# A change to a kernel

A Trainium2 kernel in raw Bass. Each change is traced through the code before it is run; then its result is given, and at the end why.

## The inputs

From the reference program:

~~~python
kernel_name = 'mk_gnn_ffn_d2_gnn_r8_7cca6f'
~~~

The reference program's inputs, by name, type and shape:

~~~text
x: float32 [1250, 1024]
src: int32 [21250]
dst: int32 [21250]
L0_gnn_W1: float32 [1024, 512]
L0_gnn_b1: float32 [512]
L0_gnn_Wg: float32 [4, 1024, 1]
L0_gnn_bg: float32 [4, 1]
L0_ffn_W: float32 [1024, 1024]
L0_ffn_Wp: float32 [256, 1024]
L0_ffn_bp: float32 [256]
L0_ffn_sim: float32 [256, 4]
L0_ffn_temp: float32 [1]
L0_ffn_Wd0: float32 [1, 1024]
L0_ffn_Wu0: float32 [1024, 1]
L0_ffn_Wd1: float32 [2, 1024]
L0_ffn_Wu1: float32 [1024, 2]
L0_ffn_Wd2: float32 [4, 1024]
L0_ffn_Wu2: float32 [1024, 4]
L0_ffn_Wd3: float32 [8, 1024]
L0_ffn_Wu3: float32 [1024, 8]
L1_gnn_W_self0: float32 [1024, 1024]
L1_gnn_W_neigh0: float32 [1024, 1024]
L1_gnn_b0: float32 [1024]
L1_gnn_W_self1: float32 [1024, 1024]
L1_gnn_W_neigh1: float32 [1024, 1024]
L1_gnn_b1: float32 [1024]
L1_ffn_router_w: float32 [8, 1024]
L1_ffn_w1: float32 [8, 1024, 512]
L1_ffn_b1: float32 [8, 512]
L1_ffn_w2: float32 [8, 512, 1024]
L1_ffn_b2: float32 [8, 1024]
~~~

## The kernel

This version passes the check below. Parts that the changes do not touch are left out, as marked.

~~~python
from contextlib import ExitStack, contextmanager
import concourse.bass as bass
from concourse import mybir
from concourse.alu_op_type import AluOpType as ALU
ACT = mybir.ActivationFunctionType
F32, F16, I32 = mybir.dt.float32, mybir.dt.float16, mybir.dt.int32
AX_X = mybir.AxisListType.X
NODES, D = 1250, 1024
NT, TP = 10, 128
NP = NT * TP
CC = 512
assert NP >= NODES + 2
P = 128
# ... lines 14 to 16 left out
EDGES, EP = 21250, 125
NCH = EDGES // EP
assert NCH * EP == EDGES
WIN = 50
NWIN = NODES // WIN
OHR = 2
GC = 5
NGR = NCH // GC
assert NGR * GC == NCH
HALF = 5 * TP
PROJ = 256
RANKS = (1, 2, 4, 8)
NR = sum(RANKS)
NE = 8
CAP = max(1, int(NODES * 2.0 / NE) + 1)
SLOT = -(-CAP // 3)
GS = 1024.0
EPS = 1e-5
SA, SW = 16.0, 256.0
UNSCALE = 1.0 / (SA * SW)
class Steps:
    def __init__(self, eng, sem):
        self.eng, self.sem, self.at, self.local = eng, sem, 0, 0
    def link(self, ins):
        ins.then_inc(self.sem, 1)
        self.at, self.local = self.at + 1, self.local + 1
        self.eng.wait_ge(self.sem, self.at)
    @contextmanager
    def loop(self, start, end, per):
        before, outer = self.at, self.local
        with self.eng.Fori(start, end) as i:
            self.at, self.local = before + (i - start) * per, 0
            yield i
            assert self.local == per, (self.local, per)
        self.at, self.local = before + (end - start) * per, outer + (end - start) * per
def tile_of(t, i):
    if isinstance(i, int):
        return t[:, i]
    v = t[:, bass.ds(i, 1)]
    names = "abc"[: len(v.shape) - 2]
    return v.rearrange(f"p o {' '.join(names)} -> p (o {names[0]}) {' '.join(names[1:])}" if names else "p o -> p o")
STEP = 3
CUTS = 2 ** STEP - 1
BITS = 30
LINKS = 14
PACK = 64
# ... lines 63 to 68 stand in the diff
    with loop(0, NT // 2 - 1, per) as r:
        stats(r + 1), tr(r, 1), ln(r + 1, 0), work(r, 0)
        tr(r + 1, 0), ln(r + 1, 1), work(r, 1)
    tr(NT // 2 - 1, 1), work(NT // 2 - 1, 0), work(NT // 2 - 1, 1)
def staged_late(loop, stats, tr, ln, steps, per=0):
    last = NT // 2 - 1
    def work(i, j, first=False):
        for step, lag in steps:
            if lag == 0:
                step(i, j)
            elif lag == -2:
                if not (isinstance(i, int) and i == last):
                    step(i + 1, j)
            elif not first:
                step(*((i, 0) if j == 1 else (i - 1, 1)))
    stats(0), ln(0, 0), ln(0, 1), tr(0, 0)
    stats(1), tr(0, 1), ln(1, 0), work(0, 0, True)
    with loop(0, last - 1, per) as r:
        tr(r + 1, 0), ln(r + 1, 1), work(r, 1)
        stats(r + 2), tr(r + 1, 1), ln(r + 2, 0), work(r + 1, 0)
    tr(last, 0), ln(last, 1), work(last - 1, 1)
    tr(last, 1), work(last, 0)
    work(last, 1)
    for step, lag in steps:
        if lag == 1:
            step(last, 1)
def chained(loop, steps, per=0, early=None):
    def at(i, j, t=None):
        for step, lag in steps:
            if t is None or 0 <= t - lag < NT:
                step(*((i, j) if lag == 0 else (i - 1, j) if lag == 2 else (i, 0) if j == 1 else (i - 1, 1)))
    at(0, 0, 0), at(0, 1, 1)
    if early:
        early()
    with loop(1, NT // 2, per) as r:
        at(r, 0), at(r, 1)
    at(NT // 2, 0, NT), at(NT // 2, 1, NT + 1)
def flow(loop, load, store, again):
    load(1, 0), load(1, 1), load(2, 0), store(0, 0)
    with loop(0, 2) as r:
        load(r + 2, 1), store(r, 1), again(r + 1, 0)
        load(r + 3, 0), store(r + 1, 0), again(r + 1, 1)
    load(4, 1), store(2, 1), again(3, 0)
    for i in (3, 4):
        store(i, 0), again(i, 1), store(i, 1)
        if i == 3:
# ... lines 115 to 119 left out
        load(r + 3, 1), store(r + 1, 0), again(r + 1, 1)
    store(2, 1), again(3, 0), store(3, 0), again(3, 1), store(3, 1), again(4, 0), ahead()
    store(4, 0), again(4, 1), store(4, 1)
def trailing(loop, work, tr, per=0):
    work(0, 0)
    with loop(0, NT // 2 - 1, per) as r:
        work(r, 1), tr(r, 0)
        work(r + 1, 0), tr(r, 1)
    work(NT // 2 - 1, 1), tr(NT // 2 - 1, 0), tr(NT // 2 - 1, 1)
def over_experts(loop, first, body, last, per=0):
    first()
    with loop(0, 2, per) as r:
        body(r, 0, 2)
        body(r, 1, 2)
    body(2, 0, 2)
    body(2, 1, 1)
    body(3, 0, 0)
    last(3, 1)
def after(i, j):
    return (i, 1) if j == 0 else (i + 1, 0)
def none(*_):
    pass
def build(nc, a):
    with ExitStack() as ctx:
        group = [ctx]
        def sb(name, shape, dt):
            return group[-1].enter_context(nc.sbuf_tensor(name, shape, dt))
        def sem(name):
            return ctx.enter_context(nc.semaphore(name))
        def sem2(name):
            return [sem(f"{name}{j}") for j in range(2)]
        def dram(name, shape, dt):
            return nc.dram_tensor(name, shape, dt).ap()
        x1_d = dram("x1_d", (NP, H), F32)
        xg_d = dram("xg_d", (NP, H), F32)
        out_d = nc.dram_tensor("out", (NP, D), F32, kind="ExternalOutput").ap()
        x2_d = dram("x2_d", (NP, D), F32)
        self_d = dram("self_d", (NP, D), F32)
        h_d = dram("h_d", (NP, 2 * D), F16)
        ps = ctx.enter_context(nc.psum_tensor("ps", [P, 8, 512], F32))
        def bank16(b):
            return ps[:, b, :].bitcast(F16)
        adj = sb("adj", [TP, NT, NP], F16)
        dinv_row = sb("dinv_row", [P, NP], F32)
        ident = sb("ident", [P, P], F32)
# ... lines 165 to 171 stand in the diff
        place = sb("place", [TP, NT, 2, 8], F32)
        tot = sb("tot", [TP, NT, 8], F32)
        posn = sb("posn", [TP, NT, 8], F32)
        sidx = sb("sidx", [SLOT, 2, 3], I32)
        thr = sb("thr", [TP, 5, 8], I32)
        nd = sb("nd", [TP, 3, 8], F32)
        bits = sb("bits", [TP, CUTS, 8], I32)
        low_bit = sb("low_bit", [TP, 8], I32)
        tri16 = sb("tri16", [TP, P], F16)
        tokg = sb("tokg", [TP, NT, 8, 4], F16)
        iota3 = sb("iota3", [TP, 3 * SLOT], F16)
        pads = sb("pads", [SLOT, 3], F32)
        eb1 = sb("eb1", [P, 8, 4], F32)
        lst = sb("lst", [SLOT, 2, 3, 4], F32)
        idx = sb("idx", [SLOT, 2, 3], I32)
        gate = sb("gate", [SLOT, 2, 3], F32)
        sgate = sb("sgate", [SLOT, 2, 3], F32)
        live = sb("live", [TP, 2], F32)
        pidx = sb("pidx", [P, 1], F32)
        bstat = sb("bstat", [TP, 2, 2, 6], F32)
        mv = sb("mv", [TP, 2, 2], F32)
        lnv = sb("lnv", [TP, 5, 2], F32)
        wa = sb("wa", [P, 2, KT, 1024], F16)
        gAL = ctx.enter_context(ExitStack())
        group.append(gAL)
        w1 = wa[:, 0, :, :].rearrange("p (s k) n -> p s (k n)", s=2).rearrange("p s (k n) -> p s k n", n=H)
        w1t = wa[:, 1, :, :].rearrange("p k n -> p (k n)").bitcast(F32).rearrange("p (k n) -> p k n", n=D)
# ... lines 199 to 205 stand in the diff
        bg = sb("bg", [TP, HOPS], F32)
        wg = sb("wg", [P, 4, 8], F32)
        mi = sb("mi", [P, 16], F32)
        gA = ExitStack()
        group.append(gA)
        w1f = sb("w1f", [P, 2, KT // 2, H], F32)
        b1 = sb("b1", [TP, H], F32)
        b1col = sb("b1col", [P, 4], F32)
        bw = sb("bw", [TP, 8], F32)
        v1 = sb("v1", [P, KT, 8], F32)
        v1s = sb("v1s", [P, KT, 16], F16)
        oh_x = sb("oh_x", [P, NGR, GC, P], F16)
        oh_s = oh_x[0:EP]
        xt = oh_x[:].rearrange("p g c n -> p (g c n)")[:, 0:2 * NT * D].bitcast(F32).rearrange("p (t n) -> p t n", n=D)
        dist = sb("dist", [EP, 2, GC, P], F16)
        bstat_a = sb("bstat_a", [TP, NT, 2, 6], F32)
        mv_a = sb("mv_a", [TP, NT, 2], F32)
        lnv_a = sb("lnv_a", [TP, 5, NT], F32)
        y = sb("y", [TP, 2, D], F32)
        yh = sb("yh", [TP, 2, D], F16)
        yl = sb("yl", [TP, 2, D], F16)
        yT = sb("yT", [P, 2, 2, KT, P], F16)
        pt = sb("pt", [TP, 2, 16], F32)
        src_i = sb("src_i", [EP, NCH], I32)
        dst_i = sb("dst_i", [EP, NCH], I32)
        rng_i = sb("rng_i", [NGR, GC * EP], I32)
        rng = w1f[0:NGR, 0].rearrange("p k n -> p (k n)")[:, 0:GC * EP]
        src_f = sb("src_f", [EP, NCH], F32)
        dst_f = sb("dst_f", [EP, NCH], F32)
        shi = sb("shi", [EP, NCH], F32)
        shw = sb("shw", [EP, NCH], F32)
        slo = sb("slo", [EP, NGR, GC], F32)
        code = sb("code", [EP, 2, NGR, GC], F32)
        ctmp = sb("ctmp", [EP, 2, NCH], F32)
        wneg = sb("wneg", [EP, 2], F32)
        io_i = sb("io_i", [P, 512], I32)
        iota128 = sb("iota128", [EP, P], F16)
        iotaw = sb("iotaw", [EP, NT * WIN], F16)
        winlo = sb("winlo", [P, NWIN], F32)
        winneg = sb("winneg", [P, NWIN], F32)
        grid = sb("grid", [P, 1], F32)
        cmm = sb("cmm", [NGR, 2], F32)
        wtmp = sb("wtmp", [NGR, 2, NWIN], F32)
        cand = sb("cand", [NGR, P], F32)
        rmin = sb("rmin", [P, 1], F32)
        rrow = sb("rrow", [1, P], F32)
        lohi_f = sb("lohi_f", [1, 2, NWIN], F32)
        lohi = sb("lohi", [1, NWIN], I32)
        oh_d = sb("oh_d", [EP, OHR, GC, NT * WIN], F16)
        zero16 = sb("zero16", [EP, NT * WIN], F16)
        dcol = sb("dcol", [TP, NT], F32)
        gA.close()
# ... lines 258 to 264 stand in the diff
        acur = sb("acur", [TP, NT], F32)
        bcur = sb("bcur", [TP, NT], F32)
        gp2 = gp[:].rearrange("p a b t n -> p a (b t) n")
        hopd = hop[:].rearrange("p a t h (d n) -> p a t (h d) n", n=P)
        th = sb("th", [TP, 2, HALF], F32)
        hm = sb("hm", [TP, 2, HALF], F32)
        xh = [gp[:, part, HOPS % 2].rearrange("p t n -> p (t n)").bitcast(F32).rearrange("p (t n) -> p t n", n=H)
              for part in range(2)]
        gL.close()
        group.pop()
        gAL.close()
        group.pop()
        gBE = ctx.enter_context(ExitStack())
        group.append(gBE)
        wb = sb("wb", [P, 2, KT, 1024], F16)
        gBC = ExitStack()
        group.append(gBC)
        tb = sb("tb", [P, 2, KT, NT, P], F16)
        cx = sb("cx", [P, 2, D], F32)
        cy = sb("cy", [TP, 1, D], F32)
        cr = sb("cr", [TP, 2, D], F32)
        bias = sb("bias", [TP, D], F32)
        btT = tb[:].rearrange("p a k t n -> p (a k t n)")[:, 0:4 * KT * P].rearrange("p (j a k n) -> p j a k n", j=2, a=2, n=P)
        wpf = tb[:].rearrange("p a k t n -> p (a k t n)")[:, 2 * 4 * KT * P:2 * 4 * KT * P + 2 * KT * (PROJ + NR)].bitcast(
            F32).rearrange("p (k n) -> p k n", k=KT)
        gB = ExitStack()
        group.append(gB)
        byh = sb("byh", [TP, 2, D], F16)
        byl = sb("byl", [TP, 2, D], F16)
        wp = sb("wp", [P, 2, KT, PROJ + NR], F16)
        bp = sb("bp", [TP, PROJ], F32)
        simn = sb("simn", [TP, 4, PROJ], F32)
        junk = sb("junk", [TP, PROJ], F32)
        q = sb("q", [TP, PROJ], F32)
        wu = sb("wu", [48, D], F32)
        wus = sb("wus", [48, D], F16)
        wul = sb("wul", [48, D], F16)
        masku = sb("masku", [48, 4], F32)
        zcat = sb("zcat", [TP, 2, 48], F16)
        zT = sb("zT", [48, P], F16)
        zr = sb("zr", [TP, 2, 16], F32)
        sml = sb("sml", [TP, 48], F32)
        sm4 = sb("sm4", [TP, 8, 4], F32)
        first4 = sb("first4", [TP, 4], F32)
        gB.close()
        group.pop()
# ... lines 311 to 355 left out
        class LN:
            def __init__(self, n, dmas=1, x=0, stats=0, ln=0, turns=0):
                self.dmas = dmas
                self.x0, self.r, self.n, self.m = x, stats, ln, turns
                self.mm, self.out = sem(f"s_{n}_mm"), sem(f"s_{n}_out")
# ... lines 361 to 372 left out
        s_dl, s_dex, s_sc, s_dc, s_rw, s_cm, s_cnt = (sem("s_" + n) for n in ("dl", "dex", "sc", "dc", "rw", "cm", "cnt"))
# ... lines 374 to 376 left out
        s_etr, s_eev, s_f1, s_f2, s_gelu, s_ehi, s_elo = (sem("s_" + n) for n in ("etr", "eev", "f1", "f2", "gelu", "ehi", "elo"))
        s_y, s_yg, s_scat, s_scd, s_wld, s_whi, s_wlo, s_b2 = (
            sem("s_y"), sem("s_yg"), sem("s_scat"), sem("s_scd"), sem2("s_wld"), sem("s_whi"), sem("s_wlo"), sem2("s_b2"))
        s_bc, s_bcc, s_wp, s_wpf, s_wf, s_ws0, s_wn0, s_ws1, s_wn1 = (sem("s_" + n) for n in ("bc", "bcc", "wp", "wpf", "wf", "ws0", "wn0", "ws1", "wn1"))
        s_pj, s_pjf, s_ss, s_nrm, s_lg, s_ex, s_zc, s_zt, s_ztc, s_bout = (
            sem("s_" + n) for n in ("pj", "pjf", "ss", "nrm", "lg", "ex", "zc", "zt", "ztc", "bout"))
# ... lines 383 to 385 left out
        s_edges, s_slo, s_ohs, s_cand, s_candT, s_rmin, s_row, s_lohi = (
            sem("s_" + n) for n in ("edges", "slo", "ohs", "cand", "candT", "rmin", "row", "lohi"))
        s_ohd, s_gfree, s_win, s_winev = sem("s_ohd"), sem("s_gfree"), sem("s_win"), sem("s_winev")
        s_deg, s_degi, s_dct, s_dis0, s_dis = (sem("s_" + n) for n in ("deg", "degi", "dct", "dis0", "dis"))
        s_hopz, s_gp, s_a, s_abc, s_arow = (sem("s_" + n) for n in ("hopz", "gp", "a", "abc", "arow"))
        s_gp0, s_prow, s_cols = sem("s_gp0"), sem("s_prow"), sem("s_cols")
        s_th, s_hm, s_hhi, s_hlo, s_half, s_gev, s_pmm, s_ghi = (
            sem("s_" + n) for n in ("th", "hm", "hhi", "hlo", "half", "gev", "pmm", "ghi"))
# ... lines 394 to 438 left out
        def transposes(pe, L, i, j, hi, lo):
# ... lines 440 to 442 left out
            for part, y_ in enumerate((hi, lo)):
                for k in range(KT):
                    ins = pe.transpose(bank16(part)[:, k * P:k * P + TP], y_[:, k * P:(k + 1) * P],
                                       ident16[0:TP, 0:TP])
            ins.then_inc(L.tr, 1)
        def evacuate(eng, copy, L, i, j, part, dst):
            t = 2 * i + j
            eng.wait_ge(L.tr, L.m + t + 1)
            copy(dst, bank16(part).rearrange("p (k n) -> p k n", n=P)[:, :, 0:TP]).then_inc(L.ev, 1)
        def group_range(eng, regs, w):
            both = eng.value_load(lohi[0:1, bass.ds(w, 1)], min_val=1, max_val=PACK * NGR)
            first, after_last = regs
            eng.reg_mov(first, both // PACK)
            eng.reg_mov(after_last, both % PACK)
            return eng.snap(first, min_val=0, max_val=NGR - 1), eng.snap(after_last, min_val=1, max_val=NGR)
        block = ctx.enter_context(nc.Block())
        @block.gpsimd
        def _(g):
            step = Steps(g, s_pool)
            link = step.link
            g.memset(one32[:], 1.0)
            g.memset(ones16[:], 1.0)
            g.memset(zero16[:], 0.0)
            g.memset(adj[:, :, NODES:NP], 0.0)
            g.memset(yT[:], 0.0)
            link(g.memset(ident[:], 0.0))
            link(g.affine_select(out=ident[:], in_=ident[:], compare_op=ALU.not_equal, fill=1.0, base=0,
                                 pattern=[[-1, P]], channel_multiplier=1))
            link(g.tensor_copy(ident16[:], ident[:]))
            link(g.iota(io_i[0:EP, 0:P], [[1, P]], base=0, channel_multiplier=0))
            link(g.tensor_copy(iota128[:], io_i[0:EP, 0:P]))
            link(g.iota(io_i[0:EP, 0:NT * WIN], [[CW, NT], [1, WIN]], base=1, channel_multiplier=0))
            link(g.tensor_copy(iotaw[:], io_i[0:EP, 0:NT * WIN]))
            link(g.iota(io_i[:, 0:NWIN], [[WIN, NWIN]], base=0, channel_multiplier=0))
            link(g.tensor_copy(winlo[:], io_i[:, 0:NWIN]))
            link(g.tensor_scalar(winneg[:], winlo[:], -1.0, None, ALU.mult))
            link(g.iota(io_i[:, 0:1], [[1, 1]], base=0, channel_multiplier=1))
            link(g.tensor_copy(pidx[:], io_i[:, 0:1]))
            link(g.tensor_copy(grid[:], pidx[:]))
            link(g.iota(io_i[0:TP, 0:NT], [[TP, NT]], base=0, channel_multiplier=1))
            for e in range(NE):
                ins = g.tensor_copy(tokg[:, :, e, 0], io_i[0:TP, 0:NT])
            link(ins)
            for c in range(3):
                link(g.iota(io_i[0:TP, 0:SLOT], [[1, SLOT]], base=c * SLOT + 1, channel_multiplier=0))
                link(g.tensor_copy(iota3[:, c * SLOT:(c + 1) * SLOT], io_i[0:TP, 0:SLOT]))
            g.memset(iota3[:, CAP:3 * SLOT], -5.0)
            link(g.memset(tri16[:], 1.0))
            link(g.affine_select(out=tri16[:], in_=tri16[:], compare_op=ALU.is_gt, fill=0.0, base=0,
                                 pattern=[[1, P]], channel_multiplier=-1))
            link(g.memset(pads[:], 0.0))
            link(g.iota(io_i[0:SLOT, 0:1], [[1, 1]], base=NODES - (CAP - 2 * SLOT), channel_multiplier=1))
            link(g.tensor_copy(pads[:, 2:3], io_i[0:SLOT, 0:1]))
            link(g.affine_select(out=pads[:, 2:3], in_=pads[:, 2:3], compare_op=ALU.is_ge, fill=0.0,
                                 base=-(CAP - 2 * SLOT), pattern=[[1, 1]], channel_multiplier=1))
            link(g.memset(live[:], 1.0))
# ... lines 499 to 505 stand in the diff
                def load(c, j):
                    g.dma_start(stage[:, j, 0:width], src(c)).then_inc(s_stage[j], 16)
                def split(c, j, u):
                    g.wait_ge(s_stage[j], 16 * u)
                    g.sem_inc(s_tick, 1)
                    st = stage[:, j, 0:width]
                    link(g.tensor_scalar(st, st, SW ** 0.5, SW ** 0.5, ALU.mult, ALU.mult))
                    link(g.tensor_copy(hi(c), st))
                    link(g.tensor_tensor(lo(c), st, hi(c), ALU.subtract))
                    g.sem_inc(done, 1)
                u0 = list(uses)
                load(0, 0), load(1, 1)
                with step.loop(0, n // 2 - 1, 6) as r:
                    for j in range(2):
                        split(2 * r + j, j, r + 1 + u0[j])
                        load(2 * r + 2 + j, j)
                for j in range(2):
                    split(n - 2 + j, j, n // 2 + u0[j])
                    uses[j] += n // 2
            def add_x(i, j):
                t = 2 * i + j
                g.wait_ge(A.out, t + 3)
                g.tensor_tensor(tile_of(xt, t)[:, 0:H], tile_of(xt, t)[:, 0:H], tile_of(gn, t), ALU.add).then_inc(s_A_add, 1)
            staged(lambda a_, b_, _: g.Fori(a_, b_), none, none, lambda i, j: ln_low(g, A, i, j, y, yh[:, j, :], yl[:, j, :]),
                   add_x)
            def codes(w, j):
                if not (isinstance(w, int) and w < 2):
                    g.wait_ge(s_win, w - 1)
                    g.sem_inc(s_tick, 1)
                link(g.tensor_copy(wneg[:, j:j + 1], winneg[0:EP, w:w + 1] if isinstance(w, int) else
                                   winneg[0:EP, bass.ds(w, 1)]))
                g.sem_inc(s_tick, 1)
                link(g.tensor_scalar(ctmp[:, j, :], dst_f[:], wneg[:, j:j + 1], -1.0, ALU.add, ALU.max))
                g.sem_inc(s_tick, 1)
                link(g.tensor_scalar(ctmp[:, j, :], ctmp[:, j, :], float(WIN), None, ALU.min))
                g.tensor_tensor(code[:, j].rearrange("p g c -> p (g c)"), ctmp[:, j, :], shw[:], ALU.add).then_inc(s_code, 1)
            g.wait_ge(s_shw, 1)
            codes(0, 0), codes(1, 1)
            with step.loop(1, NWIN // 2, 6) as r:
                codes(2 * r, 0), codes(2 * r + 1, 1)
            codes(NWIN - 1, 0)
            g.wait_ge(s_win, NWIN)
            for j in range(2):
                g.wait_ge(s_A_st[j], 16 * (NT // 2))
            g.sem_inc(s_hopz, 1)
# ... lines 551 to 572 left out
            for part in range(1, 4):
                link(g.tensor_copy(tokg[:, :, :, part], tot[:]))
                if part < 3:
                    link(g.tensor_tensor(tot[:], tot[:], tokg[:, :, :, part], ALU.subtract))
# ... lines 577 to 603 left out
        def _(sp):
# ... lines 605 to 637 left out
            for t, s_ in ((bp[:], a["bp"].partition_broadcast(TP)),
# ... lines 639 to 641 left out
                sp.dma_start(t, s_).then_inc(s_bc, 16)
# ... lines 643 to 743 left out
        def _(pe):
# ... lines 745 to 750 left out
            for k in range(4):
                ins = pe.matmul(ps[0:TP, 7, 0:8], b1col[:, k:k + 1].to_broadcast([P, TP]), wg[:, k, :],
# ... lines 753 to 757 left out
            def products(i, j):
# ... lines 759 to 762 left out
                for k in range(KT):
                    for part, ws in ((0, (0, 1)), (1, (0,))):
                        lhs = yT[:, j, part, k, :]
# ... lines 766 to 768 left out
                        width = 16 if part == 0 else 8
                        ins = pe.matmul(ps[:, 4 + j, 0:width], lhs, v1s[:, k, 0:width], start=(k == 0 and part == 0),
                                        stop=(k == KT - 1), skip_group_check=True)
# ... lines 772 to 775 left out
            pe.transpose(ps[0:P, 6, 0:NGR], cand[:], ident[0:NGR, 0:NGR]).then_inc(s_candT, 1)
            pe.wait_ge(s_rmin, 1)
            pe.matmul(ps[0:1, 7, 0:P], rmin[:, 0:1], ident[:], start=True, stop=True).then_inc(s_row, 1)
# ... lines 779 to 783 left out
            def windows(w0, w1_):
                with pe.Fori(w0, w1_) as w:
# ... lines 786 to 791 left out
                    with pe.Fori(lo, hi) as gr:
                        n = pe.snap(count, min_val=0, max_val=NGR * NWIN)
                        pe.wait_ge(s_ohd, n + 1)
                        for c in range(GC):
                            ins = pe.matmul(acc, tile_of(oh_s[:, :, c, :], gr), tile_of(oh_d[:, :, c, :], n % OHR),
                                            start=False, stop=False, skip_group_check=True)
                        ins.then_inc(s_gfree, 1)
                        pe.reg_add(count, count, 1)
                    pe.matmul(acc, zero16[:, 0:P], zero16[:], start=False, stop=True).then_inc(s_win, 1)
            def degrees(c):
                w_ = min(CC, NP - CC * c)
                for t in range(NT):
                    ins = pe.matmul(ps[:, 4 + c, 0:w_], ones16[0:TP, :], adj[:, t, CC * c:CC * c + w_],
                                    start=(t == 0), stop=(t == NT - 1))
                ins.then_inc(s_deg, 1)
            early = -(-2 * CC // WIN)
            windows(0, early + 2)
            pe.wait_ge(s_winev, early + 2)
            degrees(0), degrees(1)
            windows(early + 2, NWIN)
            pe.wait_ge(s_winev, NWIN + 2)
            degrees(2)
            pe.wait_ge(s_degi, 1)
            for t in range(NT):
                ins = pe.matmul(ps[0:TP, 3, t:t + 1], dinv_row[0:1, t * TP:(t + 1) * TP], one32[:], start=True, stop=True)
            ins.then_inc(s_dct, 1)
            def broadcast_a():
                for t in range(NT):
                    ins = pe.matmul(ps[0:TP, 5 + t // 4, (t % 4) * TP:(t % 4 + 1) * TP],
                                    acur[:, t:t + 1].to_broadcast([TP, TP]), ident[0:TP, 0:TP], start=True, stop=True)
                ins.then_inc(s_a, 1)
            def tile_hop(k, h, g, d, ring):
                if g == 0:
                    pe.wait_ge(s_gev, 10 * k + 5 * h + d + 1)
                for s_ in range(5 * g, 5 * g + 5):
                    wh, wl = (tile_of(hopd[:, part, s_, :, :], 5 * h + d) for part in range(2))
                    gh, gl = (tile_of(gp2[:, part], ring * NT + s_) for part in range(2))
                    acc = ps[:, d, :] if isinstance(d, int) else ps[:, bass.ds(d, 1), :].rearrange("p o n -> p (o n)")
                    pe.matmul(acc, wh, gh, start=(s_ == 0), stop=False, skip_group_check=True)
                    pe.matmul(acc, wh, gl, start=False, stop=False, skip_group_check=True)
                    ins = pe.matmul(acc, wl, gh, start=False, stop=(s_ == NT - 1), skip_group_check=True)
                if g == 1:
                    ins.then_inc(s_half, 1)
            def sources(k, h, g):
                pe.wait_ge(s_hlo, NT * (2 * k + h) + 5 * g + 7)
                pe.wait_ge(s_gp, 2 * k + g + 1)
                pe.sem_inc(s_tick, 1)
            def half_hop(k, h, ring):
                for g in range(2):
                    sources(k, h, g)
# ... lines 842 to 854 stand in the diff
                half_hop(k, 0, k % 2)
                pe.wait_ge(s_hlo, NT * (2 * k + 2) + 2)
                pe.sem_inc(s_tick, 1)
                chain()
# ... lines 859 to 866 stand in the diff
                pe.wait_ge(s_abc, k + 2)
                broadcast_a()
                with pe.Fori(3, 5) as d:
                    tile_hop(k, 1, 0, d, k % 2)
                sources(k, 1, 1)
                with pe.Fori(0, 5) as d:
                    tile_hop(k, 1, 1, d, k % 2)
            half_hop(HOPS - 1, 0, (HOPS - 1) % 2)
            half_hop(HOPS - 1, 1, (HOPS - 1) % 2)
            def wide(lhs, w, b, last=True):
                for k in range(KT):
                    for part, ws in ((0, (0, 1)), (1, (0,))):
                        for w_ in ws:
                            for c in range(2):
                                ins = pe.matmul(ps[:, b + c, :], lhs(part, k), w[:, w_, k, c * 512:(c + 1) * 512],
                                                start=(k == 0 and part == 0 and w_ == 0),
                                                stop=(last and k == KT - 1 and part == 1))
                return ins
            pe.wait_ge(s_wf, KT)
            pe.wait_ge(s_wp, 2)
            def ffn(i, j):
                t = 2 * i + j
                pe.wait_ge(B.ev, 2 * (B.m + t) + 4)
                pe.wait_ge(s_pjf, t + 1)
                n = 0
                for k in range(KT):
                    for part, w_ in ((0, 0), (0, 1), (1, 0)):
                        ins = pe.matmul(ps[:, 6, 0:PROJ + NR], btT[:, j, part, k, :], wp[:, w_, k, :],
                                        start=(n == 0), stop=(n == 3 * KT - 1))
                        n += 1
                ins.then_inc(s_pj, 1)
            def dense(i, j):
                t = 2 * i + j
                pe.wait_ge(B.out, t + 1)
                wide(lambda part, k: btT[:, j, part, k, :], wa, 2 + 2 * j, last=False)
            def turn_down(i, j):
                t = 2 * i + j
                pe.wait_ge(s_zc, t + 1)
                pe.sem_inc(s_tick, 1)
                pe.transpose(bank16(7)[0:48, 0:TP], zcat[:, j], ident16[0:TP, 0:TP]).then_inc(s_zt, 1)
            def up(i, j):
                t = 2 * i + j
                pe.wait_ge(s_bcc, 1)
                pe.wait_ge(s_ztc, t + 1)
                for c in range(2):
                    ins = pe.matmul(ps[:, 2 + 2 * j + c, :], zT[:], wus[:, c * 512:(c + 1) * 512], start=False, stop=True)
# ... lines 913 to 916 left out
            def own(S, w, i, j):
                t = 2 * i + j
                pe.wait_ge(S.out, t + 1)
                wide(lambda part, k: tile_of(tb[:, part, k], t), w, 2 + 2 * j).then_inc(S.mm, 1)
# ... lines 921 to 923 left out
            def means(l):
                for c in range(3):
                    w_ = min(CC, NP - CC * c)
                    with pe.Fori(0, KT // 2) as r:
                        for j in range(2):
                            f = 2 * r + j
                            pe.wait_ge(s_M_m, KT * (3 * l + c) + f + 1)
                            for s_ in range(NT):
                                for part in range(2):
                                    ins = pe.matmul(ps[:, 6 + j, 0:w_], nm[:, part, s_, bass.ds(f * P, P)],
                                                    adj[:, s_, CC * c:CC * c + w_], start=(s_ == 0 and part == 0),
                                                    stop=(s_ == NT - 1 and part == 1))
                            ins.then_inc(s_M_mm, 1)
            def neighbours(l, i, j):
                t = 2 * i + j
                pe.wait_ge(N[l].out, t + 1)
                wide(lambda part, k: tile_of(tb[:, part, k], t), wa, 2 + 2 * j).then_inc(N[l].mm, 1)
# ... lines 941 to 956 left out
            def route(i, j):
# ... lines 958 to 960 left out
                for k in range(KT):
                    pe.matmul(ps[:, 6 + j, 0:16], dyT[:, j, 0, k, :], rws[:, k, :], start=(k == 0), stop=(k == KT - 1),
                              skip_group_check=True)
                    ins = pe.matmul(ps[:, 6 + j, 0:8], dyT[:, j, 1, k, :], rws[:, k, 0:8], start=False, stop=(k == KT - 1),
                                    skip_group_check=True)
# ... lines 966 to 979 left out
            pe.matmul(ps[0:TP, 7, 0:NT * W2], tri16[:, 0:TP], marks_flat, start=True, stop=False, skip_group_check=True)
            for d in range(1, NT):
                pe.matmul(ps[0:TP, 7, d * W2:NT * W2], ones16[0:TP, 0:TP], marks_flat[:, 0:(NT - d) * W2],
                          start=False, stop=False, skip_group_check=True)
            equal = ps[0:TP, 7, 0:NT * W2].rearrange("p (t k n) -> p t k n", k=2, n=NE)[:, :, 1, :]
            for t in range(NT):
                ins = pe.matmul(equal, ones16[0:TP, 0:TP], marks[:, t, 0, :].unsqueeze(1).to_broadcast([TP, NT, NE]),
                                start=False, stop=(t == NT - 1), skip_group_check=True)
# ... lines 988 to 999 left out
            def turn(i, j):
# ... lines 1001 to 1005 left out
                for c in range(3):
                    if c:
                        pe.wait_ge(s_gelu, 4 * e + 2 * c)
                    for part in range(2):
                        for k in range(KT):
                            ins = pe.transpose(bank16(2 * c + part)[:, k * P:k * P + SLOT],
                                               gx[:, j, c, part * D + k * P:part * D + (k + 1) * P], ident16[0:SLOT, 0:SLOT])
                    ins.then_inc(s_etr, 1)
            def ffn1(i, j):
# ... lines 1015 to 1017 left out
                for h in range(4):
                    pe.wait_ge(s_gelu, 4 * e + h + 1)
                    for k in range(KT):
                        for w_, part in ((0, 0), (0, 1), (1, 0)):
                            ins = pe.matmul(ps[:, 2 + h, 0:3 * SLOT], w1b[:, j, w_, k * H + h * P:k * H + (h + 1) * P],
                                            tkT[:, j, part, k, :], start=(k == 0 and w_ == 0 and part == 0),
                                            stop=(k == KT - 1 and w_ == 1))
                    ins.then_inc(s_f1, 1)
            def ffn2(i, j):
# ... lines 1027 to 1029 left out
                for c in range(3):
                    for o in range(2):
                        pe.wait_ge(s_y, 6 * e + 2 * c + o + 1)
                        for h in range(4):
                            for part, w_ in ((0, 0), (0, 1), (1, 0)):
                                ins = pe.matmul(ps[0:SLOT, 6 + o, :], hT[:, part, h, c * SLOT:(c + 1) * SLOT],
                                                w2b[:, j, w_, h * D + o * 512:h * D + (o + 1) * 512],
                                                start=(h == 0 and part == 0 and w_ == 0), stop=(h == 3 and part == 1))
# ... lines 1038 to 1051 left out
        def _(s):
# ... lines 1053 to 1088 left out
            def copy_arow(k):
                s.wait_ge(s_a, k + 1)
                for c in range(3):
                    w_ = min(CC, NP - CC * c)
                    ins = s.activation(arow[:, CC * c:CC * c + w_], ps[0:TP, 5 + c, 0:w_], ACT.Copy)
# ... lines 1094 to 1228 left out
        def _(v):
# ... lines 1230 to 1244 left out
            for c in range(2):
                v.wait_ge(s_w1h, c + 1)
                hi, lo = (w1[:, part, c * KT // 2:(c + 1) * KT // 2, :] for part in range(2))
# ... lines 1248 to 1332 left out
            v.tensor_scalar(dsc[:], dis[:], 1.0 / (2 * SA), None, ALU.mult)
            link(v.tensor_scalar(dis16[:], dis[:], SA, None, ALU.mult))
            v.sem_inc(s_gp0, 1)
            def split_products():
                link(v.tensor_tensor(pnew[:], pcol[:], dis16[:].unsqueeze(2).to_broadcast([TP, NT, 8]), ALU.mult))
                link(v.tensor_copy(pp[:, :, 0:8], pnew[:]))
                link(v.tensor_tensor(pp[:, :, 8:16], pnew[:], pp[:, :, 0:8], ALU.subtract))
            def columns(k):
                v.tensor_copy(acur[:], pcol[:, :, bass.ds(k, 1)].rearrange("p t o -> p (t o)"))
                v.tensor_scalar(bcur[:], pcol[:, :, bass.ds(k + HOPS, 1)].rearrange("p t o -> p (t o)"),
                                bg[:, bass.ds(k, 1)], None, ALU.add).then_inc(s_abc, 1)
            def hop_half(k, h):
                with v.Fori(0, NT // 2) as r:
                    for j in range(2):
                        n = NT * (2 * k + h) + 2 * r + j
                        v.wait_ge(s_th, n + 1)
                        v.wait_ge(s_hhi, n + 1)
                        v.wait_ge(s_hlo, n + 1)
                        v.scalar_tensor_tensor(hm[:, j, :], tile_of(adj[:, :, h * HALF:(h + 1) * HALF], 2 * r + j), 2.0,
                                               th[:, j, :], ALU.mult, ALU.mult).then_inc(s_hm, 1)
                    for j in range(2):
                        n = NT * (2 * k + h) + 2 * r + j
                        v.wait_ge(s_hhi, n + 3)
                        v.tensor_tensor(tile_of(hop[:, 1, :, h, :], 2 * r + j).rearrange("p (d n) -> p d n", n=P)[:, :, 0:TP],
                                        hm[:, j, :].rearrange("p (d n) -> p d n", n=TP),
                                        tile_of(hop[:, 0, :, h, :], 2 * r + j).rearrange("p (d n) -> p d n", n=P)[:, :, 0:TP],
                                        ALU.subtract).then_inc(s_hlo, 1)
            def new_features(k, h, ring, split=True):
                for d in range(5):
                    t = 5 * h + d
                    v.wait_ge(s_half, 10 * k + t + 6)
                    v.scalar_tensor_tensor(gn[:, t, :], ps[0:TP, d, :], dsc[:, t:t + 1], gn[:, t, :],
                                           ALU.mult, ALU.add).then_inc(s_gev, 1)
                    if split:
                        v.wait_ge(s_ghi, 10 * (k + 1) + t + 1)
                        ins = v.scalar_tensor_tensor(tile_of(gp2[:, 1], ring * NT + t), gn[:, t, :], dis16[:, t:t + 1],
                                                     tile_of(gp2[:, 0], ring * NT + t), ALU.mult, ALU.subtract)
                if split:
                    ins.then_inc(s_gp, 1)
            v.sem_inc(s_gev, 5)
            v.sem_inc(s_hm, 2)
            v.sem_inc(s_hhi, 2)
            v.sem_inc(s_hlo, 2)
            columns(0)
            v.wait_ge(s_hopz, 1)
            def first_features(g_):
                for t in range(5 * g_, 5 * g_ + 5):
                    v.wait_ge(s_ghi, t + 1)
                    ins = v.scalar_tensor_tensor(gp2[:, 1, t, :], gn[:, t, :], dis16[:, t:t + 1], gp2[:, 0, t, :],
                                                 ALU.mult, ALU.subtract)
                ins.then_inc(s_gp, 1)
            first_features(0), hop_half(0, 0), first_features(1), split_products()
            link(v.reciprocal(dinv_row[:], dinv_row[:]))
# ... lines 1386 to 1396 stand in the diff
                v.sem_inc(s_tick, 1)
                hop_half(k + 1, 0)
                new_features(k, 1, (k + 1) % 2)
            hop_half(HOPS - 1, 1)
            for h in range(2):
                new_features(HOPS - 1, h, 0, False)
                v.wait_ge(s_xgl[h], 16)
                v.wait_ge(s_gev, 10 * (HOPS - 1) + 5 * h + 10)
                v.tensor_tensor(xh[h], xh[h], gn[:, 5 * h:5 * h + 5, :], ALU.add).then_inc(s_gn, 1)
            v.wait_ge(s_xg[0], 16)
            v.sem_inc(B.out, 2), v.sem_inc(s_pjf, 1)
            def constants():
                v.memset(zT[:], 0.0)
                v.memset(zcat[:], 0.0)
                link(v.memset(wus[:], 0.0))
                v.wait_ge(s_bc, 96)
                NW = 3 * NR
                v.tensor_scalar(masku[:, 2:3], pidx[0:48, :], float(NR), None, ALU.is_ge)
                link(v.tensor_scalar(masku[:, 3:4], pidx[0:48, :], float(2 * NR), None, ALU.is_lt))
                link(v.tensor_tensor(masku[:, 0:1], masku[:, 2:3], masku[:, 3:4], ALU.mult))
                v.tensor_scalar(masku[:, 1:2], masku[:, 0:1], -1.0, 1.0, ALU.mult, ALU.add)
                link(v.tensor_scalar(wu[0:NW, :], wu[0:NW, :], SW, None, ALU.mult))
                link(v.tensor_copy(wus[0:NW, :], wu[0:NW, :]))
                link(v.tensor_tensor(wul[0:NW, :], wu[0:NW, :], wus[0:NW, :], ALU.subtract))
                link(v.tensor_scalar(wul[0:NW, :], wul[0:NW, :], masku[0:NW, 0:1], None, ALU.mult))
                link(v.scalar_tensor_tensor(wus[0:NW, :], wus[0:NW, :], masku[0:NW, 1:2], wul[0:NW, :], ALU.mult, ALU.add))
                v.sem_inc(s_bcc, 1)
                for e in range(4):
                    link(v.tensor_tensor_reduce(junk[:], simn[:, e, :], simn[:, e, :], 1.0, 0.0, ALU.mult, ALU.add, sml[:, e:e + 1]))
                link(v.tensor_scalar(sml[:, 8:9], sml[:, 40:41], LOGIT_MAX, None, ALU.min))
                v.sem_inc(s_ss, 1)
                v.wait_ge(s_nrm, 1)
                link(v.tensor_scalar(sml[:, 4:8], sml[:, 4:8], 1e-12, None, ALU.max))
                link(v.reciprocal(sml[:, 20:24], sml[:, 4:8]))
                link(v.tensor_scalar(sml[:, 24:28], sml[:, 20:24], sml[:, 9:10], None, ALU.mult))
                for e in range(4):
                    ins = v.tensor_scalar(simn[:, e, :], simn[:, e, :], sml[:, 24 + e:25 + e], None, ALU.mult)
                    v.memset(first4[:, e:e + 1], float(4 - e))
                link(ins)
            def low_b(i, j):
                if isinstance(i, int) and (i, j) == (0, 0):
                    v.wait_ge(s_xg[1], 16)
                ln_low(v, B, i, j, cy, byh[:, j, :], byl[:, j, :])
                if isinstance(i, int) and (i, j) == (0, 1):
                    v.wait_ge(s_wp, 1)
                    v.scalar_tensor_tensor(wp[:, 1], wpf, SW, wp[:, 0], ALU.mult, ALU.subtract).then_inc(s_wp, 1)
# ... lines 1443 to 1467 left out
            def gate_b3(i, j):
# ... lines 1469 to 1478 left out
                for e, rank in enumerate(RANKS):
# ... lines 1480 to 1527 left out
            def means(l):
                for c in range(3):
                    nt = min(4, NT - 4 * c)
                    w_ = nt * TP
                    with v.Fori(0, KT // 2) as r:
                        for j in range(2):
# ... lines 1534 to 1537 left out
                            v.tensor_tensor(cx[:, j, 0:w_], ps[:, 6 + j, 0:w_], dinv_row[:, CC * c:CC * c + w_],
                                            ALU.mult).then_inc(s_M_m, 1)
                        for j in range(2):
                            n = KT * (3 * l + c) + 2 * r + j
                            v.wait_ge(s_M_hi, n + 3)
                            v.tensor_tensor(tile_of(tb[:, 1, :, 4 * c:4 * c + nt, :], 2 * r + j)[:, :, 0:TP],
                                            cx[:, j, 0:w_].rearrange("p (t n) -> p t n", n=TP),
# ... lines 1545 to 1615 left out
            def per_expert(x_):
                return x_.unsqueeze(1).to_broadcast([TP, NT, NE])
# ... lines 1618 to 1625 left out
            with step.loop(0, BITS // STEP, 7) as b:
                link(v.tensor_tensor(cuts[:], thr[:, 0, :].unsqueeze(1).to_broadcast([TP, CUTS, NE]), bits[:], ALU.bitwise_or))
                v.tensor_tensor(at_least[:], sc[:].unsqueeze(2).to_broadcast([TP, NT, CUTS, NE]),
                                cuts[:].bitcast(F32).unsqueeze(1).to_broadcast([TP, NT, CUTS, NE]), ALU.is_ge).then_inc(s_cm, 1)
# ... lines 1630 to 1740 left out
~~~

## The check

Each version is built for the chip and then run in the instruction-level simulator with its race detector on. The run must end, and the outputs must be finite and agree with the reference within bounds. A version can fail by a data race, a semaphore race, a deadlock, NaN or inf, wrong values, a read of memory that it has not written, or a refusal by the build. The simulator fills memory that was never written with NaN and refuses most reads of bytes that still belong to an earlier tile.

## Change 1, to the kernel above

~~~diff
--- before.py
+++ after.py
@@ -63,6 +63,7 @@
 CW = WIN + 2
 assert NT * CW < 2048 and NGR < PACK
 BY_DVE = 12
+ROWS = ((0, 3), (3, 2), (5, 3), (8, 2))
 LOGIT_MAX = 4.605170185988092
 def staged(loop, stats, tr, ln, work, per=0):
     stats(0), ln(0, 0), ln(0, 1), tr(0, 0)
@@ -165,7 +166,7 @@
         ident16 = sb("ident16", [P, P], F16)
         ones16 = sb("ones16", [P, P], F16)
         one32 = sb("one32", [1, 1], F32)
-        sel = sb("sel", [16, 8], F32)
+        sel = sb("sel", [P, 4, 8], F32)
         stage = sb("stage", [P, 2, 1024], F32)
         sc = sb("sc", [TP, NT, 8], F32)
         marks = sb("marks", [TP, NT, 2, 8], F16)
@@ -199,7 +200,7 @@
         gn = sb("gn", [TP, NT, H], F32)
         pcol = sb("pcol", [TP, NT, 8], F32)
         pnew = sb("pnew", [TP, NT, 8], F32)
-        pp = sb("pp", [TP, NT, 16], F16)
+        pp = sb("pp", [TP, NT, 32], F16)
         dis = sb("dis", [TP, NT], F32)
         dis16 = sb("dis16", [TP, NT], F32)
         dsc = sb("dsc", [TP, NT], F32)
@@ -258,7 +259,7 @@
         group.pop()
         gL = ExitStack()
         group.append(gL)
-        prow = sb("prow", [16, NT * P], F32)
+        prow = sb("prow", [P, 3 * P], F32)
         hop = sb("hop", [TP, 2, NT, 2, 5 * P], F16)
         gp = sb("gp", [TP, 2, 2, NT, H], F16)
         arow = sb("arow", [TP, NP], F32)
@@ -499,7 +500,9 @@
             link(g.affine_select(out=live[:, 0:1], in_=live[:, 0:1], compare_op=ALU.is_gt, fill=0.0,
                                  base=NODES - (NT - 1) * TP, pattern=[[0, 1]], channel_multiplier=-1))
             link(g.tensor_scalar(live[:, 1:2], live[:, 0:1], 1.0, None, ALU.subtract))
-            link(g.tensor_tensor(sel[:], ident[0:16, 0:8], ident[0:16, 8:16], ALU.add))
+            g.memset(pp[:, :, 16:32], 0.0)
+            strips = ident[:].rearrange("p (q n) -> p q n", q=4)
+            link(g.tensor_tensor(sel[:], strips[:, :, 0:8], strips[:, :, 8:16], ALU.add))
             g.sem_inc(s_const, 1)
             uses = [0, 0]
             def convert(src, n, width, hi, lo, done):
@@ -842,13 +845,14 @@
                     with pe.Fori(0, 5) as d:
                         tile_hop(k, h, g, d, ring)
             def chain():
-                for t0, n in ((0, 4), (4, 1), (5, 3), (8, 2)):
-                    for s_ in range(NT):
-                        for part, w_ in ((0, 16), (1, 8)):
-                            ins = pe.matmul(ps[0:w_, 5 + t0 // 4, (t0 % 4) * P:(t0 % 4 + n) * P], pp[:, s_, 0:w_],
+                for s_ in range(NT):
+                    for part, w_ in ((0, 32), (1, 8)):
+                        for strip, (t0, n) in enumerate(ROWS):
+                            ins = pe.matmul(ps[32 * strip:32 * strip + w_, 5, 0:n * P], pp[:, s_, 0:w_],
                                             hopd[:, part, s_, t0:t0 + n, :], start=(s_ == 0 and part == 0),
-                                            stop=(s_ == NT - 1), skip_group_check=True)
-                ins.then_inc(s_pmm, 1)
+                                            stop=(s_ == NT - 1), skip_group_check=True, tile_position=(0, 32 * strip))
+                            if s_ == NT - 1 and part == 1:
+                                ins.then_inc(s_pmm, 1)
             pe.wait_ge(s_abc, 1)
             broadcast_a()
             with pe.Fori(0, HOPS - 1) as k:
@@ -859,8 +863,9 @@
                 sources(k, 1, 0)
                 tile_hop(k, 1, 0, 0, k % 2)
                 pe.wait_ge(s_prow, k + 1)
-                for t in range(NT):
-                    ins = pe.matmul(ps[0:TP, 5, 8 * t:8 * t + 8], prow[:, t * P:t * P + TP], sel[:], start=True, stop=True)
+                for t in range(3):
+                    ins = pe.matmul(ps[0:TP, 6, 32 * t:32 * t + 32], prow[:, t * P:t * P + TP],
+                                    sel[:].rearrange("p q n -> p (q n)"), start=True, stop=True)
                 ins.then_inc(s_cols, 1)
                 with pe.Fori(1, 3) as d:
                     tile_hop(k, 1, 0, d, k % 2)
@@ -1386,11 +1391,13 @@
             with step.loop(0, HOPS - 1, 5) as k:
                 hop_half(k, 1)
                 new_features(k, 0, (k + 1) % 2)
-                v.wait_ge(s_pmm, k + 1)
-                v.tensor_copy(prow[:], ps[0:16, 5:8, :].rearrange("p b n -> p (b n)")[:, 0:NT * P]).then_inc(s_prow, 1)
+                v.wait_ge(s_pmm, 4 * k + 4)
+                v.tensor_copy(prow[:], ps[:, 5, 0:3 * P]).then_inc(s_prow, 1)
                 v.wait_ge(s_cols, k + 1)
-                link(v.tensor_tensor(pnew[:], ps[0:TP, 5, 0:8 * NT].rearrange("p (t n) -> p t n", n=8),
-                                     dsc[:].unsqueeze(2).to_broadcast([TP, NT, 8]), ALU.mult))
+                for strip, (t0, n) in enumerate(ROWS):
+                    ins = v.tensor_tensor(pnew[:, t0:t0 + n], ps[0:TP, 6, 0:96].rearrange("p (t q n) -> p q t n", q=4, n=8)[:, strip, 0:n],
+                                          dsc[:, t0:t0 + n].unsqueeze(2).to_broadcast([TP, n, 8]), ALU.mult)
+                link(ins)
                 link(v.tensor_tensor(pcol[:], pcol[:], pnew[:], ALU.add))
                 columns(k + 1)
                 split_products()
~~~

### Trace

1. The hunks in order.
- `ROWS = ((0, 3), (3, 2), (5, 3), (8, 2))`: four strips of (first tile, count).
- `sel` goes from [16, 8] to [128, 4, 8] F32.
- `pp` goes from [128, 10, 16] to [128, 10, 32] F16, allocated in `gAL`.
- `prow` goes from [16, 1280] to [128, 384] F32, in `gL`.
- GpSimd: new `g.memset(pp[:, :, 16:32], 0.0)`; `sel` is built from `strips` of `ident`.
- PE `chain()`: all outputs move to bank 5, in four quadrants, with `tile_position=(0, 32 * strip)`; `s_pmm` gets 4 increments per call.
- PE column matmuls: 3 of them, into bank 6, 32 columns each; `s_cols` is unchanged.
- DVE: waits for `s_pmm` at `4 * k + 4`, copies `ps[:, 5, 0:384]`, reads bank 6 in four `tensor_tensor` ops.

2. Space. `prow` shrinks from 5120 to 1536 bytes per partition. `pp` grows by 320 bytes and `sel` by 96. The `gA` phase grows by 416 bytes. The growth is small.

3. Who writes the new bytes of `pp`? Columns 0:16 come from `split_products`. Columns 16:32 come only from the new memset. `pp` sits in the hunk just before `gA = ExitStack()`, so it is in `gAL`, and `gA` and `gL` tensors do not overlay it. The memset has no `link`. The next instruction on the same engine is `link(g.tensor_tensor(sel[:], ...))`, then `g.sem_inc(s_const, 1)`. The Trainium skill, GPSIMD Engine Reference, describes each core serving its own 16 partitions in instruction order, with completion joined over all eight cores. It warns that consecutive Pool instructions are no barrier between cores. The `sel` instruction does not read `pp`, so that warning does not bite. Each core takes the memset before the `sel` op, and the link waits on the later one. Which engines wait on `s_const` is in lines left out. PE uses `ident` from this block long before `chain()`.

4. The `sel` values. `strips[p, q, n] = ident[p, 32q + n]`. So `sel[p, q, j] = 1` for p = 32q + j and for p = 32q + 8 + j, j < 8, and 0 elsewhere. Both inputs start at partition 0. `ident` is finished by the earlier linked `affine_select`. Rows 32q+16 to 32q+31 of `sel` are zero.

5. Shapes in `chain()`. `hopd` is "p a t (h d) n", ten destination tiles of 128 columns.
- Strip 0: partitions 0:32, tiles 0 to 2, 384 columns.
- Strip 1: partitions 32:64, tiles 3 and 4, 256 columns.
- Strip 2: partitions 64:96, tiles 5 to 7, 384 columns.
- Strip 3: partitions 96:128, tiles 8 and 9, 256 columns.

Every output fits 512 columns. No strip crosses the half boundary at tile 5. The Trainium skill, TensorE: Matmul & The Clock Gate, requires the column tile position to equal the output's start partition at 0/32/64/96 and the row to match the operands' start. Here the column is `32 * strip` in both and the operands start at partition 0. That page also measures 4×4 packing, which uses the column tile at 96. All four are the same row tile.

6. Can one strip's `start` clear another's bits? At s_ = 0, part 0, four matmuls with `start=True` are issued into bank 5. The Trainium skill, PSUM — Partial Sum Buffer, gives the zero region as the bank times the quadrants written, and says groups in different quadrants of one bank are independent. Each strip writes exactly 32 partitions of its own quadrant. Part 1 (`w_` = 8, `start=False`) adds onto partitions 32q to 32q+7, whose bits part 0 just set. For s_ = 1 to 9 both parts add. Rows 0:8 hold hi·hop_hi + hi·hop_lo, rows 8:16 hold lo·hop_hi, rows 16:32 hold zero times finite fp16 values. That is the old sum.

7. Counting `s_pmm`. The condition `s_ == NT - 1 and part == 1` holds for four matmuls per call. After call k the value is 4k + 4: 4 for k = 0, 8 for k = 1. Is the wait ambiguous? Call k + 1 lies behind `pe.wait_ge(s_prow, k + 1)` on PE, and `s_prow` is raised by the copy that follows the DVE wait. So 4k + 4 is reached only by the four increments of call k.

8. Does the copy read unwritten PSUM? `ps[:, 5, 0:384]` covers columns 256:384 of quadrants 1 and 3, which `chain()` does not write. Who wrote them? `broadcast_a()` runs after `pe.wait_ge(s_abc, 1)`, before the loop. For t = 0 to 3 it writes `ps[0:TP, 5, 0:512]`, all 128 partitions. Those bytes hold `acur` values, which are finite, under the single tensor `ps`. They are rewritten each trip. `start` clears bits, not data. So `prow` gets finite leftovers there, not NaN.

9. Do the leftovers reach a result? For t = 2, lhsT is `prow[:, 256:384]`. Output column 64 + 8q + j sums rows 32q + j and 32q + 8 + j. For q = 0 and 2 the leftovers are multiplied by zeros of `sel`, and finite times zero is zero. For q = 1 and 3 the output is garbage at columns 72:80 and 88:96. The DVE view is "p (t q n) -> p q t n", with 96 = 3·4·8, sliced `[:, strip, 0:n]`. Strips 1 and 3 have n = 2 and take t = 0, 1 only. Strip 2 takes columns 16:24, 48:56, 80:88 into `pnew[:, 5:8]` with `dsc[:, 5:8]`, tiles 5 to 7 as in step 5. The garbage is never read.

10. The three `start=True` matmuls into bank 6 each overwrite their own 32 columns and nothing accumulates, so clearing bits costs nothing.

11. Bank ordering.
- Bank 5 write against ACT's `copy_arow`: `chain()` is preceded by `pe.wait_ge(s_hlo, NT * (2 * k + 2) + 2)`, unchanged. The old chain already wrote banks 5 to 7 at this point. The link from `arow` to `s_hlo` runs through ACT lines left out.
- Bank 6 write at the column matmuls: it comes later than `chain()`, so it is behind the same wait. DVE no longer reads bank 6 in the `prow` copy.
- Bank 6 read against the next `broadcast_a()`, which writes banks 5 to 7: the four DVE reads end in `link(ins)`, then `columns(k + 1)` raises `s_abc`, and PE holds at `pe.wait_ge(s_abc, k + 2)`.
- `tile_hop` uses banks 0 to 4 during these reads, so no bank is shared.
- `prow` reuse: copy k + 1 comes after DVE passed `s_cols` at k + 1.

12. The four DVE ops write disjoint slices of `pnew`, each with one PSUM input. Only the last is linked, on a strict FIFO queue, and the link precedes the read in `pcol += pnew`. Earlier reads of `pnew` in `split_products` are linked.

13. Weighing. No certain fault was found. The riskiest new access is the copy of `ps[:, 5, 0:384]` over columns that strips 1 and 3 leave alone; `broadcast_a()` closes it by filling bank 5 first. Lesser risks are the unlinked `pp` memset and the builder's handling of `tile_position`. The version is expected to pass.

Verdict before the run: it passes the check (chance of passing: 80 in 100).

### Result

The version passed the check. It also gave the right result on a Trainium2 chip.

## Why change 1 passed

A near version failed with a data race:

~~~text
PsumBankConflict: PSUM bank conflict (core 0): PE WRITE(ps) and the earlier PE WRITE(ps) both use PSUM bank 6, partitions 0-31, and nothing orders them: the earlier instruction is PE instruction #1236 and engine PE is only synchronized with PE instructions through #1218. PSUM collision: two Tensor Engine matmuls from different row tiles (stationary operands at SBUF partitions 0 and 32, tiling mode 32x128) write the same PSUM bank quadrant (partitions 0-127 and 0-127) without ordering. The PE array runs different row tiles of one tiling mode concurrently; on trn2 this is NRT error 1004 (PSUM_COLLISION) at 4 or more fp32 columns per matmul and silently wrong sums at 1-2 columns.
[cut]
~~~

From that version to this one (the hunks that bear on the fault; one other is left out):

~~~diff
--- before.py
+++ after.py
@@ -167,5 +167,5 @@
         ones16 = sb("ones16", [P, P], F16)
         one32 = sb("one32", [1, 1], F32)
-        sel = sb("sel", [P, 8], F32)
+        sel = sb("sel", [P, 4, 8], F32)
         stage = sb("stage", [P, 2, 1024], F32)
         sc = sb("sc", [TP, NT, 8], F32)
@@ -502,8 +502,6 @@
             link(g.tensor_scalar(live[:, 1:2], live[:, 0:1], 1.0, None, ALU.subtract))
             g.memset(pp[:, :, 16:32], 0.0)
-            link(g.tensor_tensor(sel[:], ident[:, 0:8], ident[:, 8:16], ALU.add))
-            for q in range(1, 4):
-                link(g.tensor_tensor(sel[:], sel[:], ident[:, 32 * q:32 * q + 8], ALU.add))
-                link(g.tensor_tensor(sel[:], sel[:], ident[:, 32 * q + 8:32 * q + 16], ALU.add))
+            strips = ident[:].rearrange("p (q n) -> p q n", q=4)
+            link(g.tensor_tensor(sel[:], strips[:, :, 0:8], strips[:, :, 8:16], ALU.add))
             g.sem_inc(s_const, 1)
             uses = [0, 0]
@@ -866,8 +864,7 @@
                 tile_hop(k, 1, 0, 0, k % 2)
                 pe.wait_ge(s_prow, k + 1)
-                for q, (t0, n) in enumerate(ROWS):
-                    for t in range(n):
-                        ins = pe.matmul(ps[0:TP, 6, 8 * (t0 + t):8 * (t0 + t) + 8], prow[32 * q:32 * q + 16, t * P:t * P + TP],
-                                        sel[32 * q:32 * q + 16, :], start=True, stop=True, tile_position=(32 * q, 0))
+                for t in range(3):
+                    ins = pe.matmul(ps[0:TP, 6, 32 * t:32 * t + 32], prow[:, t * P:t * P + TP],
+                                    sel[:].rearrange("p q n -> p (q n)"), start=True, stop=True)
                 ins.then_inc(s_cols, 1)
                 with pe.Fori(1, 3) as d:
@@ -1398,6 +1395,8 @@
                 v.tensor_copy(prow[:], ps[:, 5, 0:3 * P]).then_inc(s_prow, 1)
                 v.wait_ge(s_cols, k + 1)
-                link(v.tensor_tensor(pnew[:], ps[0:TP, 6, 0:8 * NT].rearrange("p (t n) -> p t n", n=8),
-                                     dsc[:].unsqueeze(2).to_broadcast([TP, NT, 8]), ALU.mult))
+                for strip, (t0, n) in enumerate(ROWS):
+                    ins = v.tensor_tensor(pnew[:, t0:t0 + n], ps[0:TP, 6, 0:96].rearrange("p (t q n) -> p q t n", q=4, n=8)[:, strip, 0:n],
+                                          dsc[:, t0:t0 + n].unsqueeze(2).to_broadcast([TP, n, 8]), ALU.mult)
+                link(ins)
                 link(v.tensor_tensor(pcol[:], pcol[:], pnew[:], ALU.add))
                 columns(k + 1)
~~~

The easiest place to break was the set of column matmuls into bank 6. They stand back to back on PE with no wait between them.

The near version issued ten of them, 8 columns each, with `prow[32 * q:32 * q + 16, ...]` and `tile_position=(32 * q, 0)`. All wrote `ps[0:TP, 6, ...]`, from four row tiles. The message names stationary operands at partitions 0 and 32 in bank 6, likely a `q` = 0 matmul (#1236) and a `q` = 1 matmul.

The rule comes from the message and from the Trainium skill, PSUM — Partial Sum Buffer, which agree: different row tiles of one tiling mode may not write one bank quadrant at once, and disjoint columns do not help. At 8 columns the message predicts error 1004; no chip run of that version is shown.

The passing version contracts over all 128 partitions: `prow[:, t * P:t * P + TP]` against `sel[:].rearrange("p q n -> p (q n)")`. Its three matmuls share one row tile, so queue order is enough. The strips are separated by the zeros of the `[P, 4, 8]` `sel`, strip q landing at column 32t + 8q.

The price is reading, at t = 2, `prow` rows copied from bank 5 columns that strips 1 and 3 leave unwritten. `broadcast_a()` filled those columns with finite values, and `[:, strip, 0:n]` skips columns 72:80 and 88:96.

The trace in hindsight. Steps 6, 8 and 9 decided the forecast: independent quadrants in bank 5, finite leftovers from `broadcast_a()`, garbage columns never read.

The row-tile question was asked only for `chain()`, in step 5. Step 10 closed the bank 6 matmuls on written-bits alone and did not note that the full-partition `prow[:, ...]` keeps them in one row tile, the risk the near version shows.

Step 3 rested on left-out lines for who waits on `s_const`, and step 11 on left-out lines for the link from `arow` to `s_hlo`. The simulator run raised no race on the unlinked `pp` memset or on bank 5, the build accepted `tile_position`, and the chip run gave the right result.

To carry over. When a change packs matmuls into 32-partition strips, check for every run of matmuls into one PSUM bank with no wait between them whether the SBUF operands start at different partitions. Different row tiles of one tiling mode writing the same bank quadrant without ordering collide even on disjoint columns; column tiles of one row tile may share the bank.
